# A change to a kernel

A Trainium2 kernel in raw Bass. Each change is traced through the code before it is run; then its result is given, and at the end why.

## The inputs

From the reference program:

~~~python
kernel_name = 'mk_macaron_d1_jaxref_r4_9d5a06'
~~~

The reference program's inputs, by name, type and shape:

~~~text
L0_attn_x: float32 [4, 1024, 256]
L0_attn_lnq_s: float32 [256]
L0_attn_lnq_b: float32 [256]
L0_attn_Wq: float32 [256, 1024]
L0_attn_bq: float32 [1024]
L0_attn_lnk_s: float32 [256]
L0_attn_lnk_b: float32 [256]
L0_attn_Wk: float32 [256, 1024]
L0_attn_bk: float32 [1024]
L0_attn_lnv_s: float32 [256]
L0_attn_lnv_b: float32 [256]
L0_attn_Wv: float32 [256, 1024]
L0_attn_bv: float32 [1024]
L0_attn_Wo: float32 [1024, 256]
L0_attn_bo: float32 [256]
L0_attn_lnm_s: float32 [256]
L0_attn_lnm_b: float32 [256]
L0_attn_W1: float32 [256, 512]
L0_attn_b1: float32 [512]
L0_attn_W2: float32 [512, 256]
L0_attn_b2: float32 [256]
L0_ffn_gate_W: float32 [256, 8]
L0_ffn_W1: float32 [8, 256, 128]
L0_ffn_b1: float32 [8, 128]
L0_ffn_W2: float32 [8, 128, 256]
L0_ffn_b2: float32 [8, 256]
L0_ffn_Ws1: float32 [256, 128]
L0_ffn_bs1: float32 [128]
L0_ffn_Ws2: float32 [128, 256]
L0_ffn_bs2: float32 [256]
L0_ffn_route_scale: float32 []
~~~

## The kernel

This version passes the check below. Parts that the changes do not touch are left out, as marked.

~~~python
from contextlib import ExitStack
import numpy as np
import concourse.bass as bass
from concourse import mybir
F32 = mybir.dt.float32
F32R = mybir.dt.float32r
U32 = mybir.dt.uint32
ALU = mybir.AluOpType
ACT = mybir.ActivationFunctionType
AX = mybir.AxisListType
P = 128
B, S, D = 4, 1024, 256
TOK = B * S
H, HD = 16, 64
AHD = H * HD
# ... lines 16 to 18 left out
DC = D // P
BT = 512
NT = BT // P
NB = TOK // BT
# ... lines 23 to 26 left out
def stand_alone(eng, turns):
    eng.sem_inc(turns, 1)
# ... lines 29 to 37 left out
def ffn_phase(nc, turns, tag, src, dst, w, tail):
    PAIRS = AHD // P
    QS = float(D) ** -0.5
    with ExitStack() as ctx:
# ... lines 42 to 67 left out
        xT = m.sb("xT", [P, 2, DC, 2, BT], F32R)
# ... lines 69 to 80 left out
        gst = m.sb("gst", [P, 2, BT], F32R)
        act_out = m.sb("act_out", [P, 3, BT])
        gated = m.sb("gated", [P, 3, BT])
        hp = m.sb("hp", [P, 3, 2, BT], F32R)
        res = m.sb("res", [P, NT, D])
        if tail:
# ... lines 87 to 92 left out
            zT = m.sb("zT", [P, DC, 2, BT], F32R)
            qkv_in = m.sb("qkv_in", [P, 3, DC, AHD])
            qkv_s = m.sb("qkv_s", [P, DC, 2, AHD], F32R)
            ln = m.sb("ln", [P, 3, DC, 2])
            c_in = m.sb("c_in", [P, 3, PAIRS])
            bias = m.sb("bias", [P, PAIRS, 3])
        hid = m.ps("hid", [P, 2, BT])
        gbc = m.ps("gbc", [P, 2, BT])
        acc = m.ps("acc", [P, NT, D])
        aux = m.ps("aux", [P, 2, BT])
        names = ("veps gate_in w1_in w2_in zeroed gw_hi w1_hi w2_hi gw_lo w1_lo w2_lo b2_split b2_stack x_in xres bn stats rstd xn xT_ps xT_hi xT_lo logits neg expneg "
                 "gate gpad gT_ps gst hid gelu gbc gated h_hi h_lo out res res_out")
        if tail:
            names += " z_veps z_bn z_stats z_rs z_rstd z zn zT_ps zT_hi zT_lo zT_out z_out qkv_in qs qkv_hi qkv_lo qkv_out bias_ps bias"
        s = {n: m.sem(n) for n in names.split()}
# ... lines 108 to 124 left out
        def _(sp):
# ... lines 126 to 145 left out
            def zT_rows(i):
                return tail["zT"][bass.ds(i, 1)].rearrange("n p c k t -> p (n c k) t")
            def body(i, par):
# ... lines 149 to 152 left out
                if has(i, -1):
                    to = rows_of(dst, fixed(i - 1))
                    if tail:
                        z_to = rows_of(tail["z"], fixed(i - 1))
                if tail and has(i, -2):
# ... lines 158 to 167 left out
                if tail and has(i, -1):
                    sp.wait_ge(s["z"], i)
                    sp.dma_start(z_to, zz[:]).then_inc(s["z_out"], 16)
            def store_qkv(k):
                sp.wait_ge(s["qkv_lo"], (k + 1) * DC)
                sp.dma_start(tail["w_split"][k], qkv_s[:].bitcast(F32)).then_inc(s["qkv_out"], 16)
            sp.wait_ge(s["xn"], 1)
            sp.dma_start(xin[:, 1], rows_of(src, 1)).then_inc(s["x_in"], 16)
            if tail:
                sp.dma_start(ln[:], w["ln_qkv"]).then_inc(s["qkv_in"], 16)
                sp.dma_start(c_in[:], w["c_qkv"]).then_inc(s["qkv_in"], 16)
                for k in range(3):
                    sp.dma_start(qkv_in[:, k], w["w_qkv"][k]).then_inc(s["qkv_in"], 16)
            body(0, 0)
            if tail:
# ... lines 183 to 188 left out
            if tail:
                store_qkv(1)
            body(NB - 1, 1)
            if tail:
                store_qkv(2)
            body(NB, 0)
            if tail:
                sp.wait_ge(s["bias"], 3)
                sp.dma_start(tail["bias"], bias[:]).then_inc(s["qkv_out"], 16)
                sp.wait_ge(s["qkv_out"], 16 * 4)
            sp.wait_ge(s["res_out"], NB * 16 + 16)
            if tail:
# ... lines 201 to 204 left out
        def _(act):
            if tail:
                act.sem_inc(s["z_out"], 16)
                act.sem_inc(s["zT_out"], 16)
            act.preload_act_table(ACT.Gelu)
            act.wait_ge(s["gate_in"], 64)
            act.activation(gwp[:, :, 0, :], gw_in[:].rearrange("p (c e) -> p c e", c=DC), ACT.Identity)\
                .then_inc(s["gw_hi"], 1)
            def normalise(to, x, rstd, shift_, counted):
                for t in range(NT):
                    o = act.activation(to[:, t], x[:, t], ACT.Identity, bias=shift_[:, t:t + 1], scale=rstd[:, t:t + 1])
# ... lines 216 to 223 left out
            def qkv_hi(k, c):
                if k == 0 and c == 0:
                    act.wait_ge(s["qkv_in"], 80)
                    act.wait_ge(s["qs"], 1)
                if k > 0 and c == 0:
                    act.wait_ge(s["qkv_out"], k * 16)
                act.activation(qkv_s[:, c, 0], qkv_in[:, k, c], ACT.Identity, scale=ln[:, k, c, 0:1])\
                    .then_inc(s["qkv_hi"], 1)
            def xt_hi(i, par):
                for c in range(DC):
                    act.wait_ge(s["xT_ps"], i * DC + c + 1)
                    act.activation(xT[:, par, c, 0], aux[:, c], ACT.Identity).then_inc(s["xT_hi"], 1)
            def zt_hi(i):
                for c in range(DC):
# ... lines 238 to 240 left out
                    act.activation(zT[:, c, 0], aux[:, c], ACT.Identity).then_inc(s["zT_hi"], 1)
            def hi(i, e, first):
# ... lines 243 to 250 left out
                act.activation(hp[:, e % 3, 0], from_[:, e % 3], ACT.Identity).then_inc(s["h_hi"], 1)
            def body(i, par, first, last):
                for e in range(NE):
# ... lines 254 to 256 left out
                    act.activation(act_out[:, e % 3], hid[:, (par + e) % 2], ACT.Gelu,
                                   bias=b1[:, weights_of(e):weights_of(e) + 1]).then_inc(s["gelu"], 1)
                    if e > 0:
                        hi(i, e - 1, first)
                    elif not first:
                        hi(i - 1, E, False)
                    if e == 2 and not last:
                        xt_hi(i + 1, 1 - par)
                    if e == 4 and tail and not first:
                        z_norm(i - 1)
                    if e == 7 and tail and not first:
                        zn_norm(i - 1)
                    if e == 8 and tail and not first:
                        zt_hi(i - 1)
                    if tail and (first or last) and (first, e) in QKV_AT:
# ... lines 272 to 274 left out
            act.activation(w1p[:, 0], w1_in[:], ACT.Identity)
            act.activation(sel[:], sel_in[:], ACT.Identity).then_inc(s["w1_hi"], 1)
            act.wait_ge(s["w2_in"], 112)
            act.activation(b2hi[:], b2_in[:], ACT.Identity)
            act.activation(w2p[:, 0], w2_in[:], ACT.Identity).then_inc(s["w2_hi"], 1)
            over_blocks(act, body)
            hi(NB - 1, E, False)
            if tail:
# ... lines 283 to 286 left out
        def _(pool):
# ... lines 288 to 294 left out
            def rstds(stats, ready, rstd, veps, powed, n, minus_mean=None):
                pool.wait_ge(ready, n)
                stand_alone(pool, turns)
                if minus_mean is not None:
                    pool.tensor_scalar(minus_mean[:], stats[:, :, 0], -1.0, 0.0, ALU.mult, ALU.add)
# ... lines 300 to 304 left out
            def z_rstds(i, which):
# ... lines 306 to 308 left out
                pool.tensor_tensor(zshift[:], zshift[:], zrs[:], ALU.mult).then_inc(s["z_rstd"], 1)
# ... lines 310 to 313 left out
            def body(i, par, first, last):
                if not last:
                    x_rstd(i + 1)
                if tail and not first:
# ... lines 318 to 320 left out
                if tail and not first:
# ... lines 322 to 325 left out
            if tail:
# ... lines 327 to 329 left out
        def _(dve):
# ... lines 331 to 342 left out
            def x_norm(i, par, first):
# ... lines 344 to 346 left out
                for t in range(NT):
                    o = dve.tensor_scalar(xn[:, t], xin[:, par, t], mv[:, t, 0:1], rs[:, t:t + 1],
                                          ALU.subtract, ALU.mult)
                o.then_inc(s["xn"], 1)
            def xt_lo(i, par):
                for c in range(DC):
                    dve.wait_ge(s["xT_hi"], i * DC + c + 1)
                    dve.tensor_tensor(xT[:, par, c, 1], aux[:, c], xT[:, par, c, 0].bitcast(F32),
                                      ALU.subtract).then_inc(s["xT_lo"], 1)
            def neg_logits(i):
                ps = aux[:, 0, 0:NT * 2 * E].rearrange("p (t k e) -> p t k e", t=NT, k=2)
                dve.wait_ge(s["logits"], i + 1)
                dve.tensor_scalar(gl[:], ps[:, :, 1], -1.0, None, ALU.mult).then_inc(s["gate"], 1)
                dve.wait_ge(s["gate"], i * GC + 1)
                dve.scalar_tensor_tensor(out=nl[:], in0=ps[:, :, 0], scalar=-1.0, in1=gl[:],
                                         op0=ALU.mult, op1=ALU.add).then_inc(s["neg"], 1)
# ... lines 363 to 369 left out
            def choices(i):
# ... lines 371 to 374 left out
                link(dve.tensor_scalar(sg[:], sg[:], rsc[:, 0:1], None, ALU.mult))
# ... lines 376 to 383 left out
            def gates(i):
# ... lines 385 to 388 left out
                for k in range(TOP):
                    o = dve.tensor_tensor(wt[:, :, k], top[:, :, k], ws[:], ALU.mult)
# ... lines 391 to 394 left out
                dve.tensor_tensor(ga[:], ga[:], wt[:, :, 0:1].broadcast_to([P, NT, E]), ALU.mult)
                link(dve.tensor_tensor(gb_[:], gb_[:], wt[:, :, 1:2].broadcast_to([P, NT, E]), ALU.mult))
# ... lines 397 to 402 left out
                dve.tensor_tensor(gpad[:, :, E:2 * E], ga[:], g, ALU.subtract).then_inc(s["gpad"], 1)
# ... lines 404 to 406 left out
            def gating(i, e):
                dve.wait_ge(s["gelu"], i * NE + e + 1)
                dve.wait_ge(s["gbc"], i * E + e)
                dve.tensor_tensor(gated[:, e % 3], gbc[:, (e - 1) % 2], act_out[:, e % 3],
                                  ALU.mult).then_inc(s["gated"], 1)
            def lo(i, e):
                dve.wait_ge(s["h_hi"], i * NE + e + 1)
                from_ = act_out if shared(e) else gated
                dve.tensor_tensor(hp[:, e % 3, 1], from_[:, e % 3], hp[:, e % 3, 0].bitcast(F32),
                                  ALU.subtract).then_inc(s["h_lo"], 1)
            def result(i):
# ... lines 418 to 420 left out
                for h in range(2):
                    t = slice(2 * h, 2 * h + 2)
                    dve.scalar_tensor_tensor(out=res[:, t], in0=acc[:, t], scalar=0.5,
                                             in1=xres[:, t], op0=ALU.mult, op1=ALU.add).then_inc(s["res"], 1)
# ... lines 425 to 428 left out
                dve.wait_ge(s["z"], i + 1)
                norm_stats(zz, zst6, zmv, s["z_bn"], s["z_stats"], i * 2 + 2)
            def qkv_lo(k, c):
                dve.wait_ge(s["qkv_hi"], k * DC + c + 1)
                dve.scalar_tensor_tensor(out=qkv_s[:, c, 1], in0=qkv_in[:, k, c], scalar=ln[:, k, c, 0:1],
                                         in1=qkv_s[:, c, 0].bitcast(F32), op0=ALU.mult, op1=ALU.subtract)\
                    .then_inc(s["qkv_lo"], 1)
            def zt_lo(i):
                for c in range(DC):
                    dve.wait_ge(s["zT_hi"], i * DC + c + 1)
                    dve.tensor_tensor(zT[:, c, 1], aux[:, c], zT[:, c, 0].bitcast(F32),
                                      ALU.subtract).then_inc(s["zT_lo"], 1)
            dve.sem_inc(s["res_out"], 16)
            x_stats(0, 0)
            x_norm(0, 0, True)
            dve.wait_ge(s["gw_hi"], 1)
            dve.tensor_tensor(gwp[:, :, 1, :], gw_in[:].rearrange("p (c e) -> p c e", c=DC),
                              gwp[:, :, 0, :].bitcast(F32), ALU.subtract).then_inc(s["gw_lo"], 1)
            xt_lo(0, 0)
            neg_logits(0)
            dve.wait_ge(s["zeroed"], 3)
            dve.wait_ge(s["w1_hi"], 1)
            dve.tensor_tensor(w1p[:, 1], w1_in[:], w1p[:, 0].bitcast(F32), ALU.subtract).then_inc(s["w1_lo"], 1)
            choices(0)
            gates(0)
            dve.wait_ge(s["w2_hi"], 1)
            dve.tensor_tensor(b2lo[:], b2_in[:], b2hi[:].bitcast(F32), ALU.subtract).then_inc(s["b2_split"], 1)
            dve.wait_ge(s["b2_split"], 1)
            dve.tensor_scalar(b2_in[:], b2lo[:].bitcast(F32), rows[:, 1:2], None, ALU.mult).then_inc(s["b2_split"], 1)
            dve.wait_ge(s["b2_split"], 2)
# ... lines 459 to 468 stand in the diff
                        gating(i, e)
                    if e == 1 and not first:
                        result(i - 1)
                    if e > 0:
                        lo(i, e - 1)
                    elif not first:
                        lo(i - 1, NE - 1)
                    if e == 0:
                        gate_stack(i, par)
                    if not last:
                        if e == 0:
                            x_stats(i + 1, 1 - par)
                        if e == 1:
                            x_norm(i + 1, 1 - par, False)
                        if e == 2:
                            xt_lo(i + 1, 1 - par)
                        if e == 4:
                            neg_logits(i + 1)
                    if tail and not first:
                        if e == 3:
                            z_stats(i - 1)
                        if e == 5:
                            zz_stats(i - 1)
                    if not last:
                        if e == 7:
                            choices(i + 1)
                        if e == 8:
# ... lines 496 to 501 stand in the diff
            lo(NB - 1, E)
            result(NB - 1)
            if tail:
                z_stats(NB - 1)
                dve.wait_ge(s["bias_ps"], 1)
                for k in range(3):
                    o = dve.tensor_tensor(bias[:, :, k], gbc[:, 0, k * PAIRS:(k + 1) * PAIRS], c_in[:, k], ALU.add)
                o.then_inc(s["bias"], 1)
                dve.wait_ge(s["bias"], 1)
                dve.tensor_scalar(bias[:, :, 0], bias[:, :, 0], QS, None, ALU.mult).then_inc(s["bias"], 2)
                zz_stats(NB - 1)
                zt_lo(NB - 1)
        @block.tensor
        def _(pe):
            def transposes(i, from_, ready, done):
                pe.wait_ge(ready, i + 1)
                for c in range(DC):
                    for t in range(NT):
                        o = pe.transpose(aux[:, c, t * P:(t + 1) * P], from_[:, t, c * P:(c + 1) * P], ident[:])
                    o.then_inc(done, 1)
            def logits(i, par):
                pe.wait_ge(s["xT_lo"], i * DC + DC)
                for t in range(NT):
                    for c in range(DC):
                        for k in range(2):
                            n = 2 * E if k == 0 else E
                            o = pe.matmul(aux[:, 0, t * 2 * E:t * 2 * E + n],
                                          xT[:, par, c, k, t * P:(t + 1) * P],
                                          gwp[:, c].rearrange("p k e -> p (k e)")[:, 0:n],
                                          start=(t == 0 and c == 0 and k == 0), stop=(c == DC - 1 and k == 1),
# ... lines 532 to 577 left out
            def body(i, par, first, last):
                for e in range(NE):
# ... lines 580 to 584 left out
                    elif not first:
# ... lines 586 to 594 left out
                    if e == 8 and tail and not first:
# ... lines 596 to 606 left out
            if tail:
                for k in range(3):
                    for g in range(PAIRS):
                        for c in range(DC):
                            o = pe.matmul(gbc[:, 0, k * PAIRS + g:k * PAIRS + g + 1],
                                          qkv_in[:, k, c, g * P:(g + 1) * P], ln[:, k, c, 1:2],
# ... lines 613 to 616 left out
def attention_phase(nc, turns, tag, w, zT, w_split, bias, att):
    PAIRS = AHD // P
    STEPS = 16
    ITER = 2 * STEPS
    NIT = B * PAIRS // 2
    LAG = 3
    QT = S // P
    NP = 4
    BLOCKS = 8
    with ExitStack() as ctx:
        m = Bank(nc, ctx, tag)
        ident = m.sb("ident", [P, P])
        bsb = m.sb("bsb", [P, PAIRS, 3])
        bqk_s = m.sb("bqk_s", [P, 2])
        wqk_s = m.sb("wqk_s", [P, 2, DC, 2, P], F32R)
        wv_s = m.sb("wv_s", [P, DC, 2, 2 * P], F32R)
        z_s = m.sb("z_s", [P, DC * 2, 2, BT], F32R)
        staged = m.sb("staged", [P, 2, BT])
        q_s = m.sb("q_s", [P, 2, 2, S], F32R)
        k_s = m.sb("k_s", [P, 2, 2, 2, S], F32R)
        v_s = m.sb("v_s", [P, 2, QT, 4, HD], F32R)
        v_b = m.sb("v_b", [P, QT, 4, HD], F32R)
        pr = m.sb("pr", [P, NP, S])
        nmax = m.sb("nmax", [P, NP])
        den = m.sb("den", [P, NP])
        rden = m.sb("rden", [P, NP])
        pT = m.sb("pT", [P, 2, 2, QT, BT], F32R)
        half = m.sb("half", [P, 2, BT])
        ao = m.sb("ao", [P, 2, 2, BT])
        sc = m.ps("sc", [P, 2, S])
        tr = m.ps("tr", [P, 2, BT])
        pj = m.ps("pj", [P, BT])
        ov = m.ps("ov", [P, BT])
        s = {n: m.sem(n) for n in (
            "const z_in wqk_in wv_in v_in k_dup sc masked negmax exp rden normed tr tr_hi tr_lo "
            "pj staged head0_hi head1_hi head0_lo v_hi split pv half ov_read att att_out").split()}
        PROJ = {2: ("Q", 0), 5: ("Q", 1), 8: ("K", 0), 11: ("K", 1)}
        VALS = {7: ("V", 0), 9: ("V", 1), 12: ("V", 2), 14: ("V", 3)}
        FIRST = [("Q", 0), ("Q", 1), ("K", 0), ("K", 1), ("V", 0), ("V", 1), ("V", 2), ("V", 3)]
        PLAN = [PROJ.get(k % STEPS) or (VALS.get(k % STEPS) if k >= STEPS else None) for k in range(ITER)]
        PER = sum(x is not None for x in PLAN)
        assert PER % 2 == 0 and len(FIRST) % 2 == 0
        def before(it, k):
            return it * PER + len(FIRST) + sum(x is not None for x in PLAN[:k])
        def piece_at(it, k):
            return PLAN[k] and (*PLAN[k], before(it, k), (before(0, k)) % 2)
        def over_iterations(eng, body):
            body(0, True, False)
            with eng.Fori(1, NIT) as it:
                body(it, False, False)
            body(NIT, False, True)
        def steps(last):
            return range(LAG + 5 if last else ITER)
        def transposes_at(k, first, last):
            return not (first and k < LAG) and not (last and k >= LAG)
        def values_at(k, first):
            j = k - LAG - 4
            if first and j < 0:
                return None
            block = j // 4
            return (block // 4) % 2, (block // 2) % 2, block, j % 4
# ... lines 678 to 683 stand in the diff
        def after(it):
            return (it + 1) % NIT
        @block_.sync
        def _(sp):
            def fixed(x):
                return x if isinstance(x, int) else sp.snap(x)
            def load_z(it):
                b = fixed((it // 4) * 2)
                for half_ in range(2):
                    sp.dma_start(z_s[:, :, half_].bitcast(F32),
                                 zT[bass.ds(b + half_, 1)].rearrange("h p c k t -> p (h c k) t")).then_inc(s["z_in"], 16)
            def load_wqk(it, slot):
                g = fixed((it % 4) * 2 + slot)
                f = fixed(g * P)
                for k in range(2):
                    sp.dma_start(wqk_s[:, k].bitcast(F32).rearrange("p c l f -> p (c l) f"),
                                 w_split[k].rearrange("p c l f -> p (c l) f")[:, :, bass.ds(f, P)]).then_inc(s["wqk_in"], 16)
                sp.dma_start(bqk_s[:], bias[:, bass.ds(g, 1), 0:2].rearrange("p g k -> p (g k)"))\
                    .then_inc(s["wqk_in"], 16)
            def load_wv(it):
                f = fixed((it % 4) * 2 * P)
                sp.dma_start(wv_s[:].bitcast(F32).rearrange("p c l f -> p (c l) f"),
                             w_split[2].rearrange("p c l f -> p (c l) f")[:, :, bass.ds(f, 2 * P)]).then_inc(s["wv_in"], 16)
            def double_k(slot):
                for head, (a, b) in enumerate(((0, HD), (HD, 0))):
                    sp.dma_start(k_s[b:b + HD, slot, head].bitcast(F32), k_s[a:a + HD, slot, head].bitcast(F32))\
                        .then_inc(s["k_dup"], 16)
            def move_v():
                sp.dma_start(v_s[:, 1].bitcast(F32).rearrange("p t k f -> p (t k f)"),
                             v_b[:].bitcast(F32).rearrange("p t k f -> p (t k f)")).then_inc(s["v_in"], 16)
            def store(it, slot, pairs):
                b, hp = pair_of(it, slot)
                to = att[bass.ds(fixed(hp), 1), :, bass.ds(fixed(b * S), S)].rearrange("g p t -> p (g t)")
                sp.wait_ge(s["att"], pairs)
                sp.dma_start(to, ao[:, slot].rearrange("p h t -> p (h t)")).then_inc(s["att_out"], 16)
            sp.dma_start(ident[:], w["ident"]).then_inc(s["const"], 16)
            sp.dma_start(bsb[:], bias).then_inc(s["const"], 16)
            load_wqk(0, 0)
            load_z(0)
            load_wv(0)
            sp.wait_ge(s["split"], 4)
            double_k(0)
            load_wqk(0, 1)
            sp.wait_ge(s["split"], 8)
            load_wv(1)
            move_v()
            def body(it, first, last):
                if not first:
                    if not last:
                        sp.wait_ge(s["pv"], it * BLOCKS)
                        move_v()
                    store(it - 1, 1, it * 2)
                if last:
                    return
                sp.wait_ge(s["split"], before(it, STEPS))
                double_k(1)
                load_wqk(after(it), 0)
                load_z(after(it))
                store(it, 0, it * 2 + 1)
                sp.wait_ge(s["split"], before(it, STEPS + 12))
                double_k(0)
                load_wqk(after(it), 1)
                sp.wait_ge(s["split"], before(it, ITER))
                load_wv(after(it + 1))
            over_iterations(sp, body)
            sp.wait_ge(s["att_out"], 16 * B * PAIRS)
            sp.wait_ge(s["wv_in"], 16 * (NIT + 2))
            sp.wait_ge(s["wqk_in"], 48 * (2 * NIT + 2))
            sp.wait_ge(s["z_in"], 32 * (NIT + 1))
# ... lines 753 to 758 stand in the diff
            act.wait_ge(s["const"], 32)
            def stage(kind, n, slot, start):
                act.wait_ge(s["pj"], n + 1)
# ... lines 762 to 770 stand in the diff
                stage(kind, n, n % 2, True)
            def body(it, first, last):
                for k in steps(last):
                    tile = it * ITER + k - LAG
                    v = finished_at(k, first)
                    if v:
                        vslot, vhead, blk, _ = v
                        r, other = rows_of_head(vhead), rows_of_head(1 - vhead)
                        n = it * BLOCKS + blk
                        act.wait_ge(s["pv"], n + 1)
                        if blk % 4 == 0 and not (first and blk < 4):
                            act.wait_ge(s["att"], it * 2 + blk // 4)
                        act.activation(half[r, blk % 2], ov[other], ACT.Identity).then_inc(s["half"], 1)
                        if blk % 4 == 0 and not (first and blk < 8) and not blk < 0:
                            act.wait_ge(s["att_out"], it * 32 + (blk // 4) * 16 - 16)
                            stand_alone(act, turns)
                        g = (2 * it + blk // 4) % PAIRS
                        act.activation(ao[r, vslot, blk % 2], ov[r], ACT.Identity,
                                       bias=bsb[r, g, 2:3] if isinstance(g, int) else bsb[r, bass.ds(g, 1), 2])\
                            .then_inc(s["ov_read"], 1)
                    if transposes_at(k, first, last):
                        for part in range(2):
                            act.wait_ge(s["tr"], 2 * tile + part + 1)
                            u = (k - LAG) % ITER
                            act.activation(pT[:, (u // 4) % 2, 0, 4 * part:4 * part + 4, (u % 4) * P:(u % 4 + 1) * P],
                                           tr[:, part].rearrange("p (t q) -> p t q", t=4), ACT.Identity)\
                                .then_inc(s["tr_hi"], 1)
                    if not last:
                        u = it * ITER + k
                        act.wait_ge(s["negmax"], u + 1)
                        act.activation(pr[:, k % NP], sc[:, k % 2], ACT.Exp, bias=nmax[:, k % NP:k % NP + 1],
                                       accum_out=den[:, k % NP:k % NP + 1]).then_inc(s["exp"], 1)
                        if PLAN[k]:
                            kind, _, n, slot = piece_at(it, k)
                            stage(kind, n, slot, False)
            over_iterations(act, body)
        @block_.gpsimd
        def _(pool):
            def v_parts(slot, t):
                to = (v_s[:, 0] if slot == 0 else v_b[:])[:, 2 * t:2 * t + 2]
                return to[:, :, 0::3], to[:, :, 1:3]
            def split_values(part, n, slot, nv):
                from_ = staged[:, slot].rearrange("p (t s h f) -> p t s h f", t=2, s=2, h=2)
                pool.wait_ge(s["staged"], n + 1)
                stand_alone(pool, turns)
                for x in range(2):
                    o = pool.tensor_scalar(v_parts(x, part)[0], from_[:, :, x], 1.0, 1.0, ALU.mult, ALU.mult)
                o.then_inc(s["v_hi"], 1)
                pool.wait_ge(s["v_hi"], nv + 1)
                for x in range(2):
# ... lines 821 to 851 stand in the diff
                pool.tensor_scalar(pr[:, k % NP], pr[:, k % NP], rden[:, k % NP:k % NP + 1], 1.0,
                                   ALU.mult, ALU.mult).then_inc(s["normed"], 1)
            def body(it, first, last):
                for k in steps(last):
                    if (k > 0 and not last) or (k == 0 and not first):
                        normalise(it * ITER + k - 1, (k - 1) % ITER)
                    v = finished_at(k, first)
                    if v and v[2] % 4 == 3:
                        pool.wait_ge(s["ov_read"], it * BLOCKS + v[2] + 1)
                        pool.tensor_tensor(ao[:, v[0]], ao[:, v[0]], half[:], ALU.add).then_inc(s["att"], 1)
                    if not last and PLAN[k]:
                        kind, part, n, slot = piece_at(it, k)
                        kinds = [x and x[0] == "V" for x in PLAN[:k]]
                        nv = sum(x is True for x in kinds)
                        if kind == "V":
                            split_values(part, n, slot, it * 4 + 4 + nv)
                        else:
                            pool.wait_ge(s["normed"], it * ITER + k)
                            split_qk(kind, part, n, slot, (k // STEPS + 1) % 2, it * 8 + 4 + sum(x is False for x in kinds))
# ... lines 871 to 876 stand in the diff
                    if not last:
                        dve.wait_ge(s["sc"], u + 1)
                        if k % QT == 0:
                            dve.tensor_scalar(sc[0:1, k % 2, S - 1:S], sc[0:1, k % 2, S - 1:S], MASK, None,
                                              ALU.add).then_inc(s["masked"], 1)
                            dve.wait_ge(s["masked"], it * (ITER // QT) + k // QT + 1)
                        dve.tensor_reduce(nmax[:, k % NP:k % NP + 1], sc[:, k % 2], AX.X, ALU.max,
                                          negate=True).then_inc(s["negmax"], 1)
                    if (k == 0 and not first) or (k > 0 and not last):
                        j = (k - 1) % NP
                        dve.wait_ge(s["exp"], u)
                        dve.reciprocal(rden[:, j:j + 1], den[:, j:j + 1]).then_inc(s["rden"], 1)
                    if transposes_at(k, first, last):
                        t = (k - LAG) % ITER
                        for part in range(2):
                            dve.wait_ge(s["tr_hi"], 2 * (u - LAG) + part + 1)
                            to = pT[:, (t // 4) % 2, :, 4 * part:4 * part + 4, (t % 4) * P:(t % 4 + 1) * P]
                            dve.tensor_tensor(to[:, 1], tr[:, part].rearrange("p (t q) -> p t q", t=4),
                                              to[:, 0].bitcast(F32), ALU.subtract).then_inc(s["tr_lo"], 1)
            over_iterations(dve, body)
        @block_.tensor
        def _(pe):
# ... lines 899 to 911 stand in the diff
                    for t in range(2):
                        col = ((2 * part + t) % NT) * P
# ... lines 914 to 920 stand in the diff
                o.then_inc(s["pj"], 1)
            pe.wait_ge(s["wqk_in"], 48)
            pe.wait_ge(s["z_in"], 32)
            pe.wait_ge(s["wv_in"], 16)
            for n, (kind, part) in enumerate(FIRST):
                project(kind, part, n, True)
            def body(it, first, last):
                for k in steps(last):
                    u = it * ITER + k
                    slot, head, tile = k // STEPS, (k // QT) % 2, k % QT
                    if not last:
                        if k % STEPS == 0:
                            pe.wait_ge(s["k_dup"], it * 64 + slot * 32 + 32)
                        if not (first and k < 2):
                            pe.wait_ge(s["exp"], u - 1)
                        for kb in range(S // BT):
                            for a in range(2):
                                o = pe.matmul(sc[:, k % 2, kb * BT:(kb + 1) * BT],
                                              q_s[:, slot, head, tile * P:(tile + 1) * P],
                                              k_s[:, slot, head, a, kb * BT:(kb + 1) * BT],
                                              start=(a == 0), stop=(a == 1))
                        o.then_inc(s["sc"], 1)
                    if transposes_at(k, first, last):
                        pe.wait_ge(s["normed"], u - LAG + 1)
                        for part in range(2):
                            if not (first and k == LAG):
                                pe.wait_ge(s["tr_lo"], 2 * (u - LAG) + part - 1)
                            for j in range(4):
                                o = pe.transpose(tr[:, part, j * P:(j + 1) * P],
                                                 pr[:, (k - LAG) % NP, (4 * part + j) * P:(4 * part + j + 1) * P], ident[:])
                            o.then_inc(s["tr"], 1)
                    v = values_at(k, first)
                    if v and not (last and v[2] >= 0):
                        vslot, vhead, blk, q = v
                        if q == 0:
                            pe.wait_ge(s["tr_lo"], 2 * (u - LAG))
                            if blk == 0:
                                pe.wait_ge(s["split"], before(it, 0))
                            if blk == 4:
                                pe.wait_ge(s["v_in"], it * 16 + 16)
                            if not (first and blk == 0):
                                pe.wait_ge(s["ov_read"], it * BLOCKS + blk)
                        for kt in (2 * q, 2 * q + 1):
                            for a in range(2):
                                o = pe.matmul(ov[:], v_s[:, vslot, kt, 2 * vhead:2 * vhead + 2]
                                              .rearrange("p k f -> p (k f)"), pT[:, blk % 2, a, kt],
                                              start=(kt == 0 and a == 0), stop=(kt == QT - 1 and a == 1))
                        if q == 3:
                            o.then_inc(s["pv"], 1)
                    if not last and PLAN[k]:
                        kind, part, n, _ = piece_at(it, k)
                        if kind == "Q" and part == 0:
# ... lines 973 to 975 left out
                        if kind == "V" and part == 0:
                            pe.wait_ge(s["wv_in"], it * 16 + 32)
                        project(kind, part, n, False)
            over_iterations(pe, body)
def mlp_phase(nc, turns, tag, w, att, z, x1, x2):
    PAIRS = AHD // P
# ... lines 982 to 984 left out
    with ExitStack() as ctx:
# ... lines 986 to 993 left out
        ln = m.sb("ln", [P, DC, 2])
# ... lines 995 to 999 left out
        att_in = m.sb("att_in", [P, 2, HP, BT])
        att_s = m.sb("att_s", [P, 2, 2, PAIRS, BT], F32R)
# ... lines 1002 to 1008 left out
        hT = m.sb("hT", [P, DC, 2, BT], F32R)
        act_out = m.sb("act_out", [P, HC, BT])
        hid_s = m.sb("hid_s", [P, HC, 2, BT], F32R)
        res = m.sb("res", [P, NT, D])
        proj = m.ps("proj", [P, NT, D])
        hT_ps = m.ps("hT_ps", [P, DC, BT])
        hid = m.ps("hid", [P, 2, BT])
        acc = m.ps("acc", [P, NT, D])
        s = {n: m.sem(n) for n in (
            "w_in mhalf w1_scaled w_hi w_ready b1_ps att_in0 att_in1 att_hi att_lo z_in x_in zb x_b proj h bn stats "
            "veps rstd hn hT_ps hT_hi hT_lo hid gelu hid_hi hid_lo acc x_h res res_out").split()}
# ... lines 1020 to 1031 left out
        def _(sp):
# ... lines 1033 to 1036 left out
            def load_att(token, half):
                from_ = att[half * HP:(half + 1) * HP, :, bass.ds(token, BT)].rearrange("g p t -> p g t")
                sp.dma_start(att_in[:, half], from_).then_inc(s["att_in%d" % half], 16)
# ... lines 1040 to 1042 left out
            sp.dma_start(ln[:], w["ln_m"]).then_inc(s["w_in"], 16)
# ... lines 1044 to 1050 left out
            sp.dma_start(xin[:, 0], rows_of(x1, 0)).then_inc(s["x_in"], 16)
            for half in range(2):
                sp.wait_ge(s["att_lo"], half + 1)
                load_att(BT, half)
            for half in range(2):
                sp.wait_ge(s["att_lo"], 2 + half + 1)
                load_att(2 * BT, half)
            def body(i, par):
                if has(i, 3):
                    ahead = fixed((i + 3) * BT)
                if has(i, -1):
                    to = rows_of(x2, fixed(i - 1))
                if has(i, 1):
                    z_from, x_from = rows_of(z, fixed(i + 1)), rows_of(x1, fixed(i + 1))
                    sp.wait_ge(s["h"], i + 1)
                    sp.dma_start(zin[:, 1 - par], z_from).then_inc(s["z_in"], 16)
                if has(i, 3):
                    for half in range(2):
                        sp.wait_ge(s["att_lo"], (i + 2) * 2 + half + 1)
                        load_att(ahead, half)
# ... lines 1071 to 1079 left out
        def _(act):
            act.preload_act_table(ACT.Gelu_apprx_tanh)
            def att_hi(i, par, half):
                act.wait_ge(s["att_in%d" % half], i * 16 + 16)
                if has(i, -2):
                    act.wait_ge(s["proj"], i - 1)
                act.activation(att_s[:, par, 0, half * HP:(half + 1) * HP], att_in[:, half],
                               ACT.Identity).then_inc(s["att_hi"], 1)
            def gelu(i, hc):
                act.wait_ge(s["hid"], i * HC + hc + 1)
                act.activation(act_out[:, hc], hid[:, hc % 2], ACT.Gelu_apprx_tanh,
                               bias=b1[:, hc:hc + 1]).then_inc(s["gelu"], 1)
            def hid_hi(i, hc):
# ... lines 1093 to 1095 left out
                act.activation(hid_s[:, hc, 0], act_out[:, hc], ACT.Identity).then_inc(s["hid_hi"], 1)
            def hT_hi(i):
                for c in range(DC):
# ... lines 1099 to 1101 left out
                    act.activation(hT[:, c, 0], hT_ps[:, c], ACT.Identity).then_inc(s["hT_hi"], 1)
            act.wait_ge(s["att_in0"], 16)
            act.activation(att_s[:, 0, 0, 0:HP], att_in[:, 0], ACT.Identity).then_inc(s["att_hi"], 1)
            act.wait_ge(s["att_in1"], 16)
            act.activation(att_s[:, 0, 0, HP:PAIRS], att_in[:, 1], ACT.Identity).then_inc(s["att_hi"], 1)
            act.wait_ge(s["w_in"], 16 * NW)
            act.activation(wo[:, 0], wo_in[:], ACT.Identity).then_inc(s["w_hi"], 1)
            act.activation(w2[:, 0], w2_in[:], ACT.Identity).then_inc(s["w_hi"], 1)
            act.wait_ge(s["w1_scaled"], 1)
            act.activation(w1[:, 0], w1_in[:], ACT.Identity).then_inc(s["w_hi"], 1)
            for half in range(2):
                att_hi(1, 1, half)
# ... lines 1114 to 1158 left out
        def _(dve):
            def att_lo(i, par, half):
                dve.wait_ge(s["att_hi"], i * 2 + half + 1)
                g = slice(half * HP, (half + 1) * HP)
                dve.tensor_tensor(att_s[:, par, 1, g], att_in[:, half], att_s[:, par, 0, g].bitcast(F32),
                                  ALU.subtract).then_inc(s["att_lo"], 1)
            def hid_lo(i, hc):
                dve.wait_ge(s["hid_hi"], i * HC + hc + 1)
                dve.tensor_tensor(hid_s[:, hc, 1], act_out[:, hc], hid_s[:, hc, 0].bitcast(F32),
                                  ALU.subtract).then_inc(s["hid_lo"], 1)
            dve.sem_inc(s["res_out"], 16)
# ... lines 1170 to 1173 left out
            dve.tensor_tensor(wo[:, 1], wo_in[:], wo[:, 0].bitcast(F32), ALU.subtract).then_inc(s["w_ready"], 1)
            dve.wait_ge(s["b1_ps"], 1)
            dve.tensor_tensor(b1[:], hid[:, 0, 0:HC], b1_in[:], ALU.add)
            for c in range(DC):
                o = dve.tensor_scalar(w1_in[:, c], w1_in[:, c], ln[:, c, 0:1], None, ALU.mult)
            o.then_inc(s["w1_scaled"], 1)
            dve.wait_ge(s["w_hi"], 2)
            dve.tensor_tensor(w2[:, 1], w2_in[:], w2[:, 0].bitcast(F32), ALU.subtract).then_inc(s["w_ready"], 1)
            dve.wait_ge(s["w_hi"], 3)
            dve.tensor_tensor(w1[:, 1], w1_in[:], w1[:, 0].bitcast(F32), ALU.subtract).then_inc(s["w_ready"], 1)
            for half in range(2):
                att_lo(1, 1, half)
            def body(i, par):
# ... lines 1187 to 1204 left out
                if has(i):
# ... lines 1206 to 1208 left out
                    for t in range(NT):
                        o = dve.tensor_scalar(hn[:, t], h[:, t], mv[:, t, 0:1], rs[:, t:t + 1],
                                              ALU.subtract, ALU.mult)
# ... lines 1212 to 1217 left out
                if has(i):
                    for c in range(DC):
                        dve.wait_ge(s["hT_hi"], i * DC + c + 1)
                        dve.tensor_tensor(hT[:, c, 1], hT_ps[:, c], hT[:, c, 0].bitcast(F32),
                                          ALU.subtract).then_inc(s["hT_lo"], 1)
# ... lines 1223 to 1231 left out
        def _(pe):
# ... lines 1233 to 1241 left out
            for hc in range(HC):
                for c in range(DC):
                    o = pe.matmul(hid[:, 0, hc:hc + 1], w1_in[:, c, hc * P:(hc + 1) * P], ln[:, c, 1:2],
# ... lines 1245 to 1289 left out
def kernel(**inputs):
# ... lines 1291 to 1296 left out
    def give(name, a):
        a = _np.ascontiguousarray(a)
        arrays[f"in_{name}"] = a
        w[name] = nc.dram_tensor(f"in_{name}", a.shape, _mybir.dt.from_np(a.dtype), kind="ExternalInput").ap()
    def scratch(name, shape, dt=F32):
        return nc.dram_tensor(name, shape, dt, kind="Internal").ap()
# ... lines 1303 to 1332 left out
    x1, z, x2 = (scratch(n, (TOK, D)) for n in ("x1", "z", "x2"))
    zT = scratch("zT", (NB, P, DC, 2, BT))
    w_split = scratch("w_split", (3, P, DC, 2, AHD))
    bias = scratch("bias", (P, AHD // P, 3))
    att = scratch("att", (AHD // P, P, TOK))
    out = nc.dram_tensor("out", (TOK, D), F32, kind="ExternalOutput").ap()
    with nc.semaphore("turns") as turns:
        ffn_phase(nc, turns, "f", w["x"], x1, w, {"z": z, "zT": zT, "w_split": w_split, "bias": bias})
        attention_phase(nc, turns, "a", w, zT, w_split, bias, att)
        mlp_phase(nc, turns, "m", w, att, z, x1, x2)
# ... lines 1343 to 1345 left out
~~~

## The check

Each version is built for the chip and then run in the instruction-level simulator with its race detector on. The run must end, and the outputs must be finite and agree with the reference within bounds. A version can fail by a data race, a semaphore race, a deadlock, NaN or inf, wrong values, a read of memory that it has not written, or a refusal by the build. The simulator fills memory that was never written with NaN and refuses most reads of bytes that still belong to an earlier tile.

## Change 1, to the kernel above

~~~diff
--- before.py
+++ after.py
@@ -459,10 +459,6 @@
             dve.scalar_tensor_tensor(out=b2s[:], in0=b2hi[:].bitcast(F32), scalar=rows[:, 0:1], in1=b2_in[:],
                                      op0=ALU.mult, op1=ALU.add).then_inc(s["b2_stack"], 1)
             dve.tensor_tensor(w2p[:, 1], w2_in[:], w2p[:, 0].bitcast(F32), ALU.subtract).then_inc(s["w2_lo"], 1)
-            if tail:
-                dve.wait_ge(s["qkv_in"], 80)
-                dve.tensor_scalar(ln[:, 0, :, 0], ln[:, 0, :, 0], QS, None, ALU.mult).then_inc(s["qs"], 1)
-                dve.wait_ge(s["qs"], 1)
             def body(i, par, first, last):
                 for e in range(NE):
                     if not shared(e):
@@ -496,6 +492,10 @@
                             gates(i + 1)
                     if tail and not first and e == 8:
                         zt_lo(i - 1)
+                    if tail and first and e == 2:
+                        dve.wait_ge(s["qkv_in"], 80)
+                        dve.tensor_scalar(ln[:, 0, :, 0], ln[:, 0, :, 0], QS, None, ALU.mult).then_inc(s["qs"], 1)
+                        dve.wait_ge(s["qs"], 1)
                     if tail and (first or last) and (first, e) in QKV_AT:
                         qkv_lo(*QKV_AT[first, e])
             over_blocks(dve, body)
@@ -678,6 +678,8 @@
         def finished_at(k, first):
             v = values_at(k - 1, first) if k > 0 or not first else None
             return v if v and v[3] == 3 else None
+        def bank_of(n, start):
+            return ov if start and n % 2 else pj
         block_ = ctx.enter_context(nc.Block())
         def pair_of(it, slot):
             return it // 4, (it % 4) * 2 + slot
@@ -753,6 +755,16 @@
             sp.wait_ge(s["k_dup"], 32 * (2 * NIT + 1))
         def rows_of_head(head):
             return slice(head * HD, head * HD + HD)
+        def parts_of(kind, part, slot, pair_slot):
+            cols = slice(part * BT, part * BT + BT)
+            r0, r1 = rows_of_head(0), rows_of_head(1)
+            if kind == "Q":
+                hi = [q_s[r0, pair_slot, 0, cols], q_s[r1, pair_slot, 1, cols]]
+                lo = [q_s[r1, pair_slot, 0, cols], q_s[r0, pair_slot, 1, cols]]
+            else:
+                hi = [k_s[r0, pair_slot, 0, 0, cols], k_s[r1, pair_slot, 1, 0, cols]]
+                lo = [k_s[r0, pair_slot, 0, 1, cols], k_s[r1, pair_slot, 1, 1, cols]]
+            return (staged[r0, slot], staged[r1, slot]), hi, lo
         @block_.scalar
         def _(act):
             act.preload_act_table(ACT.Exp)
@@ -762,9 +774,9 @@
                 if not (start and n < 2):
                     act.wait_ge(s["split"], n - 1)
                 if kind == "V":
-                    o = act.activation(staged[:, slot], pj[:], ACT.Identity)
+                    o = act.activation(staged[:, slot], bank_of(n, start)[:], ACT.Identity)
                 else:
-                    o = act.activation(staged[:, slot], pj[:], ACT.Identity, bias=bqk_s[:, "QK".index(kind):"QK".index(kind) + 1])
+                    o = act.activation(staged[:, slot], bank_of(n, start)[:], ACT.Identity, bias=bqk_s[:, "QK".index(kind):"QK".index(kind) + 1])
                 o.then_inc(s["staged"], 1)
             act.wait_ge(s["wqk_in"], 48)
             for n, (kind, part) in enumerate(FIRST):
@@ -821,31 +833,26 @@
                     hi, lo = v_parts(x, part)
                     o = pool.tensor_tensor(lo, from_[:, :, x], hi.bitcast(F32), ALU.subtract)
                 o.then_inc(s["split"], 1)
-            def split_qk(kind, part, n, slot, pair_slot, nqk):
-                cols = slice(part * BT, part * BT + BT)
-                r0, r1 = rows_of_head(0), rows_of_head(1)
-                if kind == "Q":
-                    hi = [q_s[r0, pair_slot, 0, cols], q_s[r1, pair_slot, 1, cols]]
-                    lo = [q_s[r1, pair_slot, 0, cols], q_s[r0, pair_slot, 1, cols]]
-                else:
-                    hi = [k_s[r0, pair_slot, 0, 0, cols], k_s[r1, pair_slot, 1, 0, cols]]
-                    lo = [k_s[r0, pair_slot, 0, 1, cols], k_s[r1, pair_slot, 1, 1, cols]]
+            def split_qk(kind, part, n, slot, pair_slot, nqk, hi_only=False):
+                (x0, x1), hi, lo = parts_of(kind, part, slot, pair_slot)
                 pool.wait_ge(s["staged"], n + 1)
                 stand_alone(pool, turns)
-                pool.tensor_scalar(hi[0], staged[r0, slot], 1.0, 1.0, ALU.mult, ALU.mult).then_inc(s["head0_hi"], 1)
+                pool.tensor_scalar(hi[0], x0, 1.0, 1.0, ALU.mult, ALU.mult).then_inc(s["head0_hi"], 1)
                 pool.wait_ge(s["head0_hi"], nqk + 1)
                 stand_alone(pool, turns)
-                pool.tensor_scalar(hi[1], staged[r1, slot], 1.0, 1.0, ALU.mult, ALU.mult).then_inc(s["head1_hi"], 1)
+                pool.tensor_scalar(hi[1], x1, 1.0, 1.0, ALU.mult, ALU.mult).then_inc(s["head1_hi"], 1)
                 pool.wait_ge(s["head1_hi"], nqk + 1)
-                pool.tensor_tensor(lo[0], staged[r0, slot], hi[0].bitcast(F32), ALU.subtract).then_inc(s["head0_lo"], 1)
+                if hi_only:
+                    return
+                pool.tensor_tensor(lo[0], x0, hi[0].bitcast(F32), ALU.subtract).then_inc(s["head0_lo"], 1)
                 pool.wait_ge(s["head0_lo"], nqk + 1)
-                pool.tensor_tensor(lo[1], staged[r1, slot], hi[1].bitcast(F32), ALU.subtract).then_inc(s["split"], 1)
+                pool.tensor_tensor(lo[1], x1, hi[1].bitcast(F32), ALU.subtract).then_inc(s["split"], 1)
                 pool.wait_ge(s["split"], n + 1)
             for n, (kind, part) in enumerate(FIRST):
                 if kind == "V":
                     split_values(part, n, n % 2, n - 4)
                 else:
-                    split_qk(kind, part, n, n % 2, 0, n)
+                    split_qk(kind, part, n, n % 2, 0, n, hi_only=True)
             def normalise(u, k):
                 pool.wait_ge(s["rden"], u + 1)
                 stand_alone(pool, turns)
@@ -871,6 +878,13 @@
             over_iterations(pool, body)
         @block_.vector
         def _(dve):
+            for n, (kind, part) in enumerate(FIRST):
+                if kind != "V":
+                    xs, hi, lo = parts_of(kind, part, n % 2, 0)
+                    for x in range(2):
+                        dve.wait_ge(s["head%d_hi" % x], n + 1)
+                        o = dve.tensor_tensor(lo[x], xs[x], hi[x].bitcast(F32), ALU.subtract)
+                    o.then_inc(s["split"], 1)
             def body(it, first, last):
                 for k in steps(last):
                     u = it * ITER + k
@@ -899,13 +913,16 @@
             PARTS = ((0, 0), (0, 1), (1, 0))
             pe.wait_ge(s["const"], 32)
             def project(kind, part, n, start):
-                if not (start and n == 0):
+                bank = bank_of(n, start)
+                if not start:
                     pe.wait_ge(s["staged"], n)
+                elif n >= 2:
+                    pe.wait_ge(s["staged"], n - 1)
                 if kind in "QK":
                     i = 0
                     for c in range(DC):
                         for a, b in PARTS:
-                            o = pe.matmul(pj[:], wqk_s[:, "QK".index(kind), c, a], z_s[:, c * 2 + b, part],
+                            o = pe.matmul(bank[:], wqk_s[:, "QK".index(kind), c, a], z_s[:, c * 2 + b, part],
                                           start=(i == 0), stop=(i == 5))
                             i += 1
                 else:
@@ -914,7 +931,7 @@
                         i = 0
                         for c in range(DC):
                             for a, b in PARTS:
-                                o = pe.matmul(pj[:, t * 2 * P:(t + 1) * 2 * P],
+                                o = pe.matmul(bank[:, t * 2 * P:(t + 1) * 2 * P],
                                               z_s[:, c * 2 + a, part // 2, col:col + P], wv_s[:, c, b],
                                               start=(i == 0), stop=(i == 5))
                                 i += 1
~~~

### Trace

1. The hunks in order.
- FFN vector prologue: the `ln[:, 0, :, 0]` scaling, its wait on `qkv_in` and the `qs` increment are removed.
- FFN vector body: the same three lines return at `first and e == 2`, before `qkv_lo`.
- `bank_of(n, start)`: odd start pieces use PSUM bank `ov`, all others use `pj`.
- `parts_of`: slices of `q_s`, `k_s` and `staged`, shared by two engines.
- Scalar `stage`: reads `bank_of(n, start)`.
- Pool `split_qk`: `hi_only` returns before the low halves; used for start pieces 0 to 3.
- Vector prologue in attention: computes those low halves and increments `split`.
- PE `project`: chosen bank, and the start wait becomes `staged >= n - 1` from n = 2.

2. Does the moved `qs` leave a reader early? Scalar takes `act.wait_ge(s["qs"], 1)` before its first read of `ln` for k = 0, and Vector's `qkv_lo` follows the block in program order. The bias matmul reads column 1 of `ln`, not column 0. A `QKV_AT` entry for (0, 0) at e below 2 would make a cycle, but the `QKV_AT` table is left out, so no fault is claimed here. The wait on `qkv_in` for 80 is met by SP's five DMAs, issued after `xn` reaches 1 and before `body(0, 0)`.

3. PSUM banks in the start pieces. Piece 0 writes `pj`, piece 1 writes `ov`, and piece 2 writes `pj` after `staged >= 1`, so piece 0 has been read. Piece 3 writes `ov` after `staged >= 2`, and piece 7 writes `ov` after `staged >= 6`, so piece 5 has been read. The first loop piece, n = 8, waits `staged >= 8`. Both tensors are one 2 KiB bank, `BT` = 512 fp32 values.

4. Does the value matmul enter `ov` too early? For block 0, q = 0, PE waits `split >= before(0, 0)` = 8. With eight start pieces in total, that needs piece 7's split, which follows `staged >= 8`. Scalar has then read `ov` for piece 7, so this closes by total count whatever order the increments arrive in.

5. Operands of the new Vector instructions. For Q, head 0, `lo[0]` is `q_s[r1, ...]` while both inputs start at partition 0; the inputs `x0` and `hi[0]` share a quadrant. For head 1 both inputs start at partition 64. The two-SBUF-input hang condition needs inputs in different quadrants, so it does not arise. `hi` is read as F32 after `head0_hi` or `head1_hi` reaches n + 1, which Pool increments on the writing instruction.

6. Who now increments `split`? Vector does so for pieces 0 to 3 with `o.then_inc(s["split"], 1)`. Pool does so for V pieces 4 to 7 in `split_values`. Before the change Pool made all eight, and `pool.wait_ge(s["split"], n + 1)` closed each QK piece. That wait is skipped by `if hi_only: return`.

7. Is Pool's first increment (piece 4) ordered after Vector's fourth (piece 3)? Pool's chain for piece 4 is `staged >= 5`, which comes from Scalar's `stage` for n = 4. That takes `act.wait_ge(s["split"], n - 1)`, that is `split >= 3`, so Vector's pieces 0 to 2 only, and `pj >= 5`, which on PE needed `staged >= 3`. Pool itself waits for `head1_hi >= 4`, its own high half. Nothing in this chain contains Vector's low half for piece 3. The two increments are unordered.

8. Which waits does that reach? Scalar's `stage` for n = 5 waits `split >= 4` before overwriting `staged[:, 1]`, which Vector reads for piece 3. SP waits `split >= 4` before `double_k(0)`, which copies `k_s` high and low halves, including those of K part 1. Pool's V piece can supply the fourth count while Vector's `lo[1]` for piece 3 is unfinished. The engines run independently and synchronise only through semaphores, as the Trainium skill's overview page says, so likely timing does not close this. A wait that different increments can meet stands, with a data race behind it. The initial `sem_inc` on `res_out` elsewhere differs: that increment precedes on Vector the `res` that leads to the store.

9. Removed increments: `head0_lo`. At start, Pool formerly incremented it four times. `hi_only` returns first, and Vector's new code increments only `split`. In the loop, `split_qk` gets `nqk` = `it * 8 + 4 + ...`. On the first trip, k = 2, `PLAN[2]` is ("Q", 0), so `nqk` = 4. Pool issues the low half, raising `head0_lo` from 0 to 1, then takes `pool.wait_ge(s["head0_lo"], nqk + 1)`, that is 5. No other line increments this semaphore.

10. So Pool stops there for ever. Its next `normalise` never runs, PE's `normed` wait at the following steps starves, and the run hangs on every schedule that gets that far. `head0_hi` and `head1_hi` still received four start increments, so their waits of 5 are met.

11. Ranking. Two faults stand: the unordered `split` increments in the start pieces, and the `head0_lo` hang in the loop. The missing order between Vector's piece 3 and Pool's piece 4 is present on every schedule, and the waits for 4 are reached before Pool's k = 2 step. A race detector that works from ordering should report it there, before the hang can show. If that report were not made, the hang is certain. The forecast is a semaphore race first, with deadlock as the close alternative.

Verdict before the run: it fails with a semaphore race (chance of passing: 2 in 100).

### Result

The version failed with a semaphore race.

~~~text
SemaphoreRace: Pool (I-3820) increments semaphore 179:a_split from 4 to 5 and is not ordered after SP (I-2715)'s wait for it >= 4, which can be met by DVE (I-4434) (incremented it to 4) and also by this update: on hardware the wait may pass after either.
~~~

## Trying a fix

Step 7 found it: Pool I-3820 raises `a_split` 4 to 5 without DVE I-4434's count of 4, so either meets SP I-2715's wait. Piece 4 needs that count first. Step 9's `head0_lo` shortfall is mended too: Pool alone increments it, so its target drops by four.

~~~diff
--- before.py
+++ after.py
@@ -846,9 +846,11 @@
                     return
                 pool.tensor_tensor(lo[0], x0, hi[0].bitcast(F32), ALU.subtract).then_inc(s["head0_lo"], 1)
-                pool.wait_ge(s["head0_lo"], nqk + 1)
+                pool.wait_ge(s["head0_lo"], nqk - 3)
                 pool.tensor_tensor(lo[1], x1, hi[1].bitcast(F32), ALU.subtract).then_inc(s["split"], 1)
                 pool.wait_ge(s["split"], n + 1)
             for n, (kind, part) in enumerate(FIRST):
                 if kind == "V":
+                    if n == 4:
+                        pool.wait_ge(s["split"], 4)
                     split_values(part, n, n % 2, n - 4)
                 else:
~~~

Pool's fifth `split` increment now follows Vector's four, so the waits for 4 on SP and Scalar are safe. Vector's piece 3 needs only Pool's earlier high halves, so no cycle forms. In the loop `nqk` starts at 4 and `head0_lo` at 0, so the target 1 is met and both rise by eight a trip. What remains is a hidden fault in the later phases or in the new Vector operands. Chance of passing: 88 in 100.

The patched version passed the check.

The run passed, so the check accepts both edits, the added wait and the lowered target; neither was tested alone, and the patched version was not run on a chip. The increment called Pool's fifth before the run is the fifth on `split` and Pool's first. The added wait cures the race by ordering Pool's piece 4 after Vector's low halves, where Vector keeps the work. It gives up some overlap: Pool's high half for piece 4 waits too, though only its last instruction raises `split`. The wait could stand just before that instruction.

## Why change 1 failed

An increment that a wait for at least a count did not count is safe when ordered after the wait or after the counted increments; the message applies that rule. In the passing kernel Pool made all the increments itself, in order. A wait on an absolute count also needs every increment in that count: `head0_lo` had lost four.

On a chip `double_k(0)` may copy an unfinished low half of `k_s`, and Scalar may overwrite `staged[:, 1]`. Harm is possible, not run.

The trace in hindsight. The forecast was right. Steps 7 and 8 decided it: `split >= 3` covers Vector's pieces 0 to 2, and SP's wait for 4 can be met by either engine. The result settles that this race is reported before the hang, which step 11 had rested on a supposition about the checker.

The second fault, in steps 9 and 10, holds by the code, but that hang was not run: the patched version mends its count in the same try. Step 2 left `QKV_AT` open, since its lines are left out; the patched version passed with that move kept.

To carry over. When part of a piece of work moves to another engine, list every semaphore that it incremented: check that no wait's count can now be met by either engine unordered, and that later waits on absolute counts still receive the increments of the removed lines.
